# A change to a kernel

A Trainium2 kernel in Tile. Each change is traced through the code before it is run; then its result is given, and at the end why.

## The inputs

From the reference program:

~~~python
kernel_name = 'mk_conv_attn_hybrid_d2_conv_nchw128_a59702'
def setup_inputs(seed: int = 0):
    np.random.seed(seed)
    _w = jnp.asarray
    def _rec_inputs():
        import jax
        import jax.numpy as jnp
        _gk = jax.random.key(seed)
        x = -0.0006537 + 1.001 * jax.random.normal(jax.random.fold_in(_gk, 1), (8, 128, 48, 48), jnp.float32)
        return x
    x = _rec_inputs()
    def _L0_conv_setup():
        import jax, jax.numpy as jnp
        import numpy as np
        EMB = 16
        def _pos_table(side_len, d=EMB):
            pe = np.array([[p / np.power(10000.0, 2 * (j // 2) / d) for j in range(d)] if p != 0 else np.zeros(d) for p in range(side_len)])
            pe[1:, 0::2] = np.sin(pe[1:, 0::2])
            pe[1:, 1::2] = np.cos(pe[1:, 1::2])
            return jnp.asarray(pe, dtype=jnp.float32)
        def _pos_embeddings(side_len, d=EMB):
            t = _pos_table(side_len, d).reshape(d, side_len)
            px = jnp.broadcast_to(t[:, :, None], (d, side_len, side_len))
            py = jnp.broadcast_to(t[:, None, :], (d, side_len, side_len))
            return jnp.concatenate([px, py], axis=0)
        key = jax.random.key(seed)
        ks = jax.random.split(key, 7)
        B, C, S = (8, 128, 48)
        K = V = 128
        Cin = C + 2 * EMB
        sc = 0.02
        return {'x': jax.random.normal(ks[0], (B, C, S, S), dtype=jnp.float32), 'Wq': jax.random.normal(ks[1], (K, Cin), dtype=jnp.float32) * sc, 'bq': jax.random.normal(ks[2], (K,), dtype=jnp.float32) * sc, 'Wk': jax.random.normal(ks[3], (K, Cin), dtype=jnp.float32) * sc, 'bk': jax.random.normal(ks[4], (K,), dtype=jnp.float32) * sc, 'Wv': jax.random.normal(ks[5], (V, Cin), dtype=jnp.float32) * sc, 'bv': jax.random.normal(ks[6], (V,), dtype=jnp.float32) * sc}
    _L0_conv_all = _L0_conv_setup()
    _L0_conv_in = {k: v for k, v in _L0_conv_all.items() if k in ('Wq', 'bq', 'Wk', 'bk', 'Wv', 'bv', )}
    del _L0_conv_all
    def _L1_attn_setup():
        import jax, jax.numpy as jnp
        import numpy as np
        TEMPERATURE = 1.0
        key = jax.random.key(seed)
        x = jax.random.normal(key, (4, 4096, 128), dtype=jnp.float32)
        return {'x': x}
    _L1_attn_all = _L1_attn_setup()
    _L1_attn_in = {k: v for k, v in _L1_attn_all.items() if k in ()}
    del _L1_attn_all
    def _L1_ffn_setup():
        import jax, jax.numpy as jnp
        import numpy as np
        BN_EPS = 1e-05
        key = jax.random.key(seed)
        k1, k2, k3 = jax.random.split(key, 3)
        B, T, I, H = (64, 2048, 128, 128)
        x = jax.random.normal(k1, (B, T, I), dtype=jnp.float32)
        W = jax.random.normal(k2, (H, I), dtype=jnp.float32) * (1.0 / np.sqrt(I))
        V = jnp.linalg.qr(jax.random.normal(k3, (H, H), dtype=jnp.float32))[0]
        gamma = jnp.ones((H,), dtype=jnp.float32)
        beta = jnp.zeros((H,), dtype=jnp.float32)
        return {'x': x, 'W': W, 'V': V, 'gamma': gamma, 'beta': beta}
    _L1_ffn_all = _L1_ffn_setup()
    _L1_ffn_in = {k: v for k, v in _L1_ffn_all.items() if k in ('W', 'V', 'gamma', 'beta', )}
    del _L1_ffn_all
    return {
        "x": x,
        "L0_conv_Wq": _L0_conv_in["Wq"],
        "L0_conv_bq": _L0_conv_in["bq"],
        "L0_conv_Wk": _L0_conv_in["Wk"],
        "L0_conv_bk": _L0_conv_in["bk"],
        "L0_conv_Wv": _L0_conv_in["Wv"],
        "L0_conv_bv": _L0_conv_in["bv"],
        "L1_ffn_W": _L1_ffn_in["W"],
        "L1_ffn_V": _L1_ffn_in["V"],
        "L1_ffn_gamma": _L1_ffn_in["gamma"],
        "L1_ffn_beta": _L1_ffn_in["beta"],
    }
~~~

## The kernel

This version passes the check below. Parts that the changes do not touch are left out, as marked.

~~~python
import math
from collections import deque
from contextlib import ExitStack
from functools import partial
import numpy as np
import concourse.bass as bass
import concourse.tile as tile
from concourse import mybir
from concourse.bass import ds, ts
from concourse.masks import make_identity
from concourse._compat import with_exitstack
F32 = mybir.dt.float32
AF = mybir.ActivationFunctionType
ALU = mybir.AluOpType
AX = mybir.AxisListType
PSUM = bass.MemoryType.PSUM
DRAM = bass.MemoryType.DRAM
EMB = 16
NPE = 2 * EMB
GROUPS = 32
MASKED = -10000.0
SEGS = 96
SEG_GROUPS = 3
# ... lines 24 to 37 left out
    py = np.broadcast_to(t[:, None, :], (EMB, side, side))
# ... lines 39 to 41 left out
def general_path(ctx: ExitStack, tc: tile.TileContext, x, wq, bq, wk, bk, wv, bv, w_ffn, v_ffn, gamma, beta, pe, out):
    nc = tc.nc
    B, C, H, W = x.shape
    N = H * W
    P = 128
# ... lines 47 to 49 left out
    QC = 384
    NQ = N // QC
    QB = QC // P
    SCALE = 1.0 / math.sqrt(P)
    x_v = x.rearrange("b c h w -> b c (h w)")
    cpool = ctx.enter_context(tc.tile_pool(name="const", bufs=1))
    dpool = ctx.enter_context(tc.tile_pool(name="dram", bufs=1, space=DRAM))
    xs = cpool.tile([P, N, B], F32, tag="xs", name="xs")
    t2_d = dpool.tile([P, B, N], F32, tag="t2_d", name="t2_d")
    ident = cpool.tile([P, P], F32, tag="ident", name="ident")
# ... lines 60 to 64 left out
    stats = cpool.tile([P, B * NQ, 6], F32, tag="stats", name="stats")
    w1 = cpool.tile([P, P], F32, tag="w1", name="w1")
    w1T = cpool.tile([P, P], F32, tag="w1T", name="w1T")
    vT_f = cpool.tile([P, P], F32, tag="vT_f", name="vT_f")
    nc.scalar.dma_start(w1, w_ffn)
    gb = cpool.tile([P, 2], F32, tag="gb", name="gb")
# ... lines 71 to 77 left out
    with ExitStack() as actx:
        apool = actx.enter_context(tc.tile_pool(name="aconst", bufs=1))
        big = actx.enter_context(tc.tile_pool(name="big", bufs=1))
        big2 = actx.enter_context(tc.tile_pool(name="big2", bufs=2))
# ... lines 82 to 84 left out
        work = actx.enter_context(tc.tile_pool(name="work", bufs=2))
        small = actx.enter_context(tc.tile_pool(name="small", bufs=3))
# ... lines 87 to 91 left out
        def psum_t(name):
            return ps_t.tile([P, CH], F32, tag="t", name=name)
# ... lines 94 to 96 left out
        def load_x(b):
            xbuf[b] = big2.tile([P, N], F32, tag="x", name=f"x_{b}")
            for h in range(2):
                nc.sync.dma_start(xbuf[b][:, ts(h, N // 2)], x_v[b, :, ts(h, N // 2)])
        load_x(0)
        pe_sb = apool.tile([NPE + 1, N], F32, tag="pe", name="pe_sb")
# ... lines 103 to 140 left out
        tp = psum_t("tp_ffn")
# ... lines 142 to 183 left out
        def project(b):
            xn = xnbuf.pop(b)
            q = big.tile([P, N], F32, tag="q", name=f"q_{b}")
            k = big.tile([P, N], F32, tag="k", name=f"k_{b}")
            vT = big.tile([P, N], F32, tag="vT", name=f"vT_{b}")
            for n0 in range(0, N, CH):
                n = min(CH, N - n0)
                for j, dst, scale in ((0, q, SCALE), (1, k, 1.0), (2, vT, 1.0)):
                    ps = psum_s(f"pj_{b}_{n0}_{j}")
                    if j < 2:
                        nc.tensor.matmul(ps[:, :n], wT[:, j, :], xn[:, ds(n0, n)], start=True, stop=False)
                        nc.tensor.matmul(ps[:, :n], wpT[:, j, :], pe_sb[:, ds(n0, n)], start=False, stop=True)
                    else:
                        for m in range(0, n, P):
                            nc.tensor.matmul(ps[:, ds(m, P)], xn[:, ds(n0 + m, P)], wT[:, j, :], start=True, stop=False)
                            nc.tensor.matmul(ps[:, ds(m, P)], pe_sb[:, ds(n0 + m, P)], wpT[:, j, :], start=False, stop=True)
                    tmp = work.tile([P, CH], F32, tag="lr", name=f"lr_{b}_{n0}_{j}")
                    nc.scalar.activation(tmp[:, :n], ps[:, :n], AF.Copy, scale=0.01 * scale)
                    nc.vector.scalar_tensor_tensor(dst[:, ds(n0, n)], ps[:, :n], scale, tmp[:, :n], ALU.mult, ALU.max)
                    pop()
            pop(len(pend))
            return q, k, vT
        def causal_attention(b, q, k, vT):
# ... lines 207 to 228 left out
            def exponentials(i, ss, nm):
                cs = small.tile([P, 8], F32, tag="cs", name=f"cs_{b}_{i}")
                ps = []
# ... lines 232 to 240 left out
            def attend(i, ps, cs):
# ... lines 242 to 256 left out
                before = None
                for j in range(len(ch)):
# ... lines 259 to 262 left out
                    before = (j, pT)
# ... lines 264 to 271 left out
                on = work.tile([P, P], F32, tag="on", name=f"on_{b}_{i}")
                nc.vector.tensor_scalar_mul(on, o[:, 0:P], rl)
                return on
            def tail(i, on):
# ... lines 276 to 280 left out
                def tokens():
# ... lines 282 to 284 left out
                    st = small.tile([P, 6], F32, tag="st", name=f"st_{b}_{i}")
# ... lines 286 to 288 left out
                    rs = small.tile([P, 1], F32, tag="rs", name=f"rs_{b}_{i}")
                    rsqrt(small, rs, mv[:, 1:2], 1e-5, "l1")
                    c["mv"], c["rs"] = mv, rs
                def normed():
# ... lines 293 to 299 left out
            before = None
            for i in range(NB):
# ... lines 302 to 307 left out
                before = (i, *exponentials(i, ss, nm))
# ... lines 309 to 313 left out
        def full_attention(b, xhT, xh, done):
            xt = xbuf[b]
            LAG = 2
            def tail(j, o, acc):
# ... lines 318 to 329 left out
                def tokens():
# ... lines 331 to 333 left out
                    x2 = work.tile([P, QC], F32, tag="x2", name=f"x2_{b}_{j}")
                    nc.vector.tensor_copy(x2, tp[:, :QC])
                    mv = small.tile([P, QB, 2], F32, tag="mv2", name=f"mv2_{b}_{j}")
                    for g in range(QB):
                        st = small.tile([P, 6], F32, tag="st2", name=f"st2_{b}_{j}_{g}")
                        nc.vector.bn_stats(st, x2[:, ts(g, P)])
                        nc.vector.bn_aggr(mv[:, g, :], st)
                    rs = small.tile([P, QB], F32, tag="rs2", name=f"rs2_{b}_{j}")
                    rsqrt(small, rs, mv[:, :, 1], 1e-5, "l2")
                    c["x2"], c["mv"], c["rs"] = x2, mv, rs
                def normed():
                    x2 = c["x2"]
# ... lines 346 to 352 left out
                        nc.tensor.transpose(tp[:, ts(g, P)], c["x2"][:, ts(g, P)], ident)
# ... lines 354 to 359 left out
            for j in range(NQ):
                o = psum_o(f"o1_{b}_{j}")
                acc = work.tile([P, QC], F32, tag="acc", name=f"acc_{b}_{j}")
                ps = {}
# ... lines 364 to 391 left out
    LS = N // SEGS
    TS = 8 * LS
    TZ = CH // B
    with ExitStack() as rctx:
        rc = rctx.enter_context(tc.tile_pool(name="rconst", bufs=1))
# ... lines 397 to 433 left out
        for t in range(N):
# ... lines 435 to 447 left out
            if ss == TS - 1:
# ... lines 449 to 452 left out
                g, s0 = divmod(jj * TS // LS, SEGS // SEG_GROUPS)
# ... lines 454 to 457 left out
        self.steps, self.at, self.done = deque(steps), at, 0
class Stream:
    HOP = 0.15
    def __init__(self):
        self.now, self.chains = 0.0, []
        self.free = {"DVE": 0.0, "ACT": 0.0, "POOL": 0.0}
    def spend(self, cost, ready=0.0):
        self.now = max(self.now, ready) + cost
        return self.now
    def then(self, at, ops):
        for engine, us in ops:
            if engine:
                at = max(at + self.HOP, self.free[engine]) + us
# ... lines 471 to 474 left out
    def add(self, steps, after=0.0):
        chain = Chain(steps, self.now + after)
        self.chains.append(chain)
        return chain
# ... lines 479 to 484 left out
        chain.at = self.then(end, ops)
        work()
    def tick(self):
        for _ in range(2):
# ... lines 489 to 492 left out
    def advance(self, chain, done):
        while chain.done < done:
            self.run(chain)
    def finish(self, chain):
        while chain.steps:
            self.run(chain)
        self.now = max(self.now, chain.at)
@with_exitstack
def fast_path(ctx: ExitStack, tc: tile.TileContext, x, pe, w_ffn, out, x_tok, w_qkv, w_pos, v_t, gamma_beta, flag):
    nc = tc.nc
    B, C, H, W = x.shape
    N = H * W
    P = 128
# ... lines 506 to 508 left out
    QC = 384
    NQ = N // QC
    QB = QC // P
    SCALE = 1.0 / math.sqrt(P)
    US = 4 / 2400.0
    x_v = x.rearrange("b c h w -> b c (h w)")
    cpool = ctx.enter_context(tc.tile_pool(name="const", bufs=1))
    dpool = ctx.enter_context(tc.tile_pool(name="dram", bufs=1, space=DRAM))
    LS = N // SEGS
    SG = SEGS // SEG_GROUPS
    SJ = QC // LS
    wx = cpool.tile([P, LS, B, SEGS], F32, tag="wx", name="wx")
    t2_d = dpool.tile([SEG_GROUPS, P, LS, B, SG], F32, tag="t2_d", name="t2_d")
    LM = LS - 4
    posb_d = dpool.tile([P, NQ, 3, QC], F32, tag="posb_d", name="posb_d")
    SQ = 32
    R = P // SQ
    ident = cpool.tile([P, P], F32, tag="ident", name="ident")
# ... lines 527 to 531 left out
    stats = cpool.tile([P, B * NQ, 6], F32, tag="stats", name="stats")
    bound = cpool.tile([P, B], F32, tag="bound", name="bound")
    w1 = cpool.tile([P, P], F32, tag="w1", name="w1")
    w1T = cpool.tile([P, P], F32, tag="w1T", name="w1T")
    vT_f = cpool.tile([P, P], F32, tag="vT_f", name="vT_f")
    gb = cpool.tile([P, 2], F32, tag="gb", name="gb")
# ... lines 538 to 542 left out
    with ExitStack() as actx:
        apool = actx.enter_context(tc.tile_pool(name="aconst", bufs=1))
# ... lines 545 to 547 left out
        pbp = actx.enter_context(tc.tile_pool(name="pbp", bufs=2))
        tpool = actx.enter_context(tc.tile_pool(name="tpool", bufs=2))
        gpool = actx.enter_context(tc.tile_pool(name="gpool", bufs=3))
        qp = actx.enter_context(tc.tile_pool(name="qp", bufs=4))
        work = actx.enter_context(tc.tile_pool(name="work", bufs=2))
        work1 = actx.enter_context(tc.tile_pool(name="work1", bufs=1))
        small = actx.enter_context(tc.tile_pool(name="small", bufs=3))
        small2 = actx.enter_context(tc.tile_pool(name="small2", bufs=2))
# ... lines 556 to 560 left out
        def psum_t(name):
            return ps_t.tile([P, CH], F32, tag="t", name=name)
        holders = {}
        def chunk_tile(tag, name, holder=None, steps=0, bufs=2):
            if holder is not None:
                before = holders.setdefault(tag, deque([({}, 0)] * bufs))
                old, n = before.popleft()
                before.append((holder, steps))
                if "chain" in old:
                    st.advance(old["chain"], n)
            return (work if bufs == 2 else work1).tile([P, QC], F32, tag=tag, name=name)
# ... lines 572 to 574 left out
        def load_x(b, pieces=2):
            xbuf[b] = big.tile([P, N], F32, tag="x", name=f"x_{b}")
            for h in range(pieces):
                nc.sync.dma_start(xbuf[b][:, ts(h, N // pieces)], x_v[b, :, ts(h, N // pieces)])
        load_x(0, 3)
# ... lines 580 to 593 left out
        )
        shift = apool.tile([P, 1], F32, tag="shift", name="shift")
        nc.gpsimd.memset(shift, LN_SHIFT)
        wT = apool.tile([P, 3, P], F32, tag="wT", name="wT")
        pe_sb = [gpool.tile([P, N // 2], F32, tag="g", name=f"pe_{h}") for h in range(2)]
        wpT = tpool.tile([P, N // 2], F32, tag="t", name="wpT")[:, : 3 * P].rearrange("p (j c) -> p j c", j=3)
# ... lines 600 to 609 stand in the diff
            nc.vector.tensor_scalar_mul(s, s, 1.0 / P)
            nc.vector.tensor_scalar(w1, w1, s, None, ALU.subtract)
            tp = psum_t("tp_ffn")
            nc.tensor.transpose(tp[:, 0:P], w1, ident)
            nc.vector.tensor_copy(w1T, tp[:, 0:P])
        same = apool.tile([P, R, SQ], F32, tag="same", name="same")
        nc.gpsimd.memset(same, 0.0)
        for r in range(1 - R, R):
            nc.gpsimd.affine_select(
                out=same, in_=same, compare_op=ALU.not_equal, fill=1.0, base=r * SQ, pattern=[[0, R], [-1, SQ]], channel_multiplier=1
            )
        mine = apool.tile([P, NQ - 1, R, QB], F32, tag="mine", name="mine")
        nc.gpsimd.memset(mine, 1.0)
        nc.gpsimd.affine_select(
            out=mine, in_=mine, compare_op=ALU.is_ge, fill=0.0, base=0, pattern=[[0, NQ - 1], [-SQ, R], [0, QB]], channel_multiplier=1
        )
        nc.gpsimd.affine_select(
            out=mine, in_=mine, compare_op=ALU.is_ge, fill=0.0, base=SQ - 1, pattern=[[0, NQ - 1], [SQ, R], [0, QB]], channel_multiplier=-1
        )
        st = Stream()
# ... lines 630 to 633 left out
        def group_norm(b):
            xt = xbuf[b]
            c = {}
            def part1():
                gs = small2.tile([P, NQ, 6], F32, tag="gn_st", name=f"gn_st_{b}")
                for j in range(NQ):
                    nc.vector.bn_stats(gs[:, j, :], xt[:, ts(j, QC)])
# ... lines 641 to 643 left out
            def part2():
                mv = c["mv"]
                tp = psum_t(f"gn_m_{b}")
# ... lines 647 to 652 left out
                nc.vector.scalar_tensor_tensor(e, d, d, mv[:, 1:2], ALU.mult, ALU.add)
                c["mg"], c["e"] = mg, e
            def part3():
                tp = psum_t(f"gn_v_{b}")
                nc.tensor.matmul(tp[:, 0:1], grp, c["e"], start=True, stop=True)
                rs = small.tile([P, 1], F32, tag="gn_rs", name=f"gn_rs_{b}")
                rsqrt(small, rs, tp[:, 0:1], 1e-5, "gn")
# ... lines 660 to 666 stand in the diff
            pe_c = pe_sb[n // (NQ // 2)][: NPE + 1, ts(n % (NQ // 2), QC)]
            ps = psum_s(f"pb_{n}_{j}")
            if j < 2:
                nc.tensor.matmul(ps[:, :QC], wpT[: NPE + 1, j, :], pe_c, start=True, stop=True)
            else:
                for m in range(0, QC, P):
                    nc.tensor.matmul(ps[:, ds(m, P)], pe_c[:, ds(m, P)], wpT[: NPE + 1, j, :], start=True, stop=True)
            nc.scalar.copy(pos[0, n][:, j, :], ps[:, :QC])
# ... lines 675 to 687 stand in the diff
                    vals[b] = big.tile([P, N], F32, tag="vT", name=f"vT_{b}")
                    largest[b] = small2.tile([P, 2, NQ], F32, tag="largest", name=f"largest_{b}")
                mg, rs = norm_of[b]
                c["xn"] = chunk_tile("xn", f"xn_{b}_{n}", c, 4 + len(own))
                nc.vector.tensor_scalar(c["xn"], xbuf[b][:, cols], mg, rs, ALU.subtract, ALU.mult)
            def part(j):
                def f():
                    xn = c["xn"]
                    ps = psum_s(f"pj_{b}_{n}_{j}")
                    if j < 2:
                        nc.tensor.matmul(ps[:, :QC], wT[:, j, :], xn, start=True, stop=True)
                    else:
                        for m in range(0, QC, P):
                            nc.tensor.matmul(ps[:, ds(m, P)], xn[:, ds(m, P)], wT[:, j, :], start=True, stop=True)
                    z = chunk_tile("z", f"z_{b}_{n}_{j}")
                    nc.vector.tensor_add(z, ps[:, :QC], c["pb"][:, j, :])
                    if j == 0:
# ... lines 705 to 720 stand in the diff
            steps += [(part(j), QC * US, [("DVE", 0.0 if j < 2 else 4.5)]) for j in range(3)]
            c["chain"] = projected[b, n] = st.add(steps)
        def bounds(b):
            qk = small.tile([P, 2], F32, tag="qk", name=f"qk_{b}")
            nc.vector.tensor_reduce(qk, largest[b], AX.X, ALU.max)
            nc.vector.tensor_mul(bound[:, b : b + 1], qk[:, 0:1], qk[:, 1:2])
        def moments(y, name, tag):
            mv = small.tile([P, QB, 2], F32, tag=f"mv_{tag}", name=f"mv_{name}")
            for g in range(QB):
                s6 = small.tile([P, 6], F32, tag=f"st_{tag}", name=f"st_{name}_{g}")
                nc.vector.bn_stats(s6, y[:, ts(g, P)])
# ... lines 732 to 735 left out
        def root(ve, name, tag):
            rs = small.tile([P, QB], F32, tag=f"rs_{tag}", name=f"rs_{name}")
            nc.gpsimd.tensor_tensor(rs, ve, mhalf, ALU.pow)
            return rs
        def normalize(dst, y, mv, rs):
            for g in range(QB):
                nc.vector.tensor_scalar(dst[:, ts(g, P)], y[:, ts(g, P)], mv[:, g, 0:1], rs[:, g : g + 1], ALU.subtract, ALU.mult)
        def transposed(src, name):
            tp = psum_t(name)
            for g in range(QB):
                nc.tensor.transpose(tp[:, ts(g, P)], src[:, ts(g, P)], ident)
            return tp
        def turned_back(src, name):
            tp = psum_t(name)
            out_ap = tp[:, :QC].rearrange("p (a g r) -> p g a r", a=R, g=QB)
            for g in range(QB):
                nc.tensor.transpose(out_ap[:, g], src[:, ts(g, P)], ident)
            return tp
        def by_block(tile_ap):
            return tile_ap.rearrange("p (g a r) -> p a g r", a=R, g=QB)
# ... lines 756 to 758 left out
        class Causal:
# ... lines 760 to 762 left out
            def items():
                chunks = []
                for j in range(NQ):
                    others, own = list(range(QB * j)), list(range(QB * j, QB * (j + 1)))
# ... lines 767 to 807 left out
            def after(self, j, o):
# ... lines 809 to 814 left out
                at = st.then(st.now, [("ACT", 0.5)])
                y = t1p.tile([P, QC], F32, tag="t1t", name=f"t1t_{b}_{j}")
                nc.sync.dma_start(y, x_tok[b, j])
                def turn():
# ... lines 819 to 822 left out
                def sums():
# ... lines 824 to 826 left out
                    own = small.tile([P, R, QB], F32, tag="ownc", name=f"ownc_{b}_{j}")
                    nc.vector.tensor_mul(own.rearrange("p a g -> p (a g)"), tp[:, :k], mine[:, 0].rearrange("p a g -> p (a g)"))
                    ri = small.tile([P, QB], F32, tag="ric", name=f"ric_{b}_{j}")
                    nc.vector.tensor_reduce(ri, own.rearrange("p a g -> p g a"), AX.X, ALU.add)
                    nc.vector.reciprocal(ri, ri)
                    c["ri"] = ri
                def residual():
                    to = transposed(o_sb, f"oc_t_{b}_{j}")
                    for g in range(QB):
                        nc.vector.scalar_tensor_tensor(
                            y[:, ts(g, P)], to[:, ts(g, P)], c["ri"][:, g : g + 1], y[:, ts(g, P)], ALU.mult, ALU.add
# ... lines 838 to 840 left out
                def rooted():
                    c["rs"] = root(c["ve"], f"c{b}_{j}", "l1")
                def normed():
                    if j == 0:
                        x_hat[b] = (
                            big.tile([P, NB, P], F32, tag="xhT", name=f"xhT_{b}"), big.tile([P, N], F32, tag="xh", name=f"xh_{b}")
                        )
                    c["y"] = x_hat[b][0][:, QB * j : QB * (j + 1), :].rearrange("p g c -> p (g c)")
                    normalize(c["y"], t1_tok[b, j], c["mv"], c["rs"])
                def back():
                    tp = transposed(c["y"], f"tb_{b}_{j}")
                    nc.scalar.copy(x_hat[b][1][:, cols], tp[:, :QC])
                c["chain"] = normed_chunks[b, j] = st.add([
                    (turn, 0.0, [("DVE", 1.05)]),
                    (sums, 0.15, [("DVE", 0.55)]),
                    (residual, 0.35, [("DVE", 2.6)]),
                    (rooted, 0.0, [("POOL", 0.9)]),
                    (normed, 0.0, [("DVE", 1.1)]),
                    (back, 0.35, [("ACT", 0.5)]),
                ], max(at, st.free["DVE"]) + 0.2 - st.now)
        class Full:
            def __init__(self, b):
# ... lines 863 to 869 stand in the diff
                for j in range(NQ):
                    behind = list(range(j + 1, NQ))
                    ahead = [("direct", QB * n + g) for n in ([0] + behind if j == 0 else behind + [j]) for g in range(QB)]
                    turn = [("turned", i, g) for i in range(j) for g in range(QB)]
                    both = [((k + 0.5) / len(ahead), w) for k, w in enumerate(ahead)]
                    both += [((k + 0.5) / len(turn), w) for k, w in enumerate(turn)]
                    chunks.append([w for _, w in sorted(both, key=lambda e: e[0])])
                return listed(chunks)
            def load(self):
                i, j = self.pairs[len(self.loaded)]
                d, _ = self.stored[i, j]
                g = gpool.tile([P, R, QB, QB, SQ], F32, tag="g", name=f"g_{self.b}_{i}_{j}")
                for r in range(R):
                    nc.sync.dma_start(
                        g[ts(r, SQ)].rearrange("c a j m r -> c a (j m r)"),
# ... lines 885 to 891 stand in the diff
                        self.load()
            def turned(self, j, m, p, ready):
# ... lines 894 to 899 stand in the diff
                    t[:, :, :, g, :].rearrange("p b j r -> p j b r"), p.rearrange("p (j b r) -> p j b r", j=QB, b=R)
# ... lines 901 to 909 stand in the diff
                        self.tsum[j][:, n - j - 1, :], t.rearrange("p b j m r -> p (b j) (m r)"), AX.X, ALU.add
                    )
                    st.then(at, [("DVE", 1.35)])
                    del self.tiles[n]
            def begin(self, j, what, first):
                b = self.b
                if first and j == 0:
                    self.rows = small2.tile([P, NB, NQ], F32, tag="rows", name=f"rows_{b}")
                if j == 0:
                    st.finish(normed_chunks[b, what[1] // QB])
                if first and b + 1 < B:
                    if j == 1:
                        norm_chain[b + 1] = st.add(group_norm(b + 1))
                    if j == NQ - 2:
                        st.finish(norm_chain[b + 1])
                        project(b + 1, 0)
                self.prefetch()
# ... lines 927 to 932 stand in the diff
                xh = x_hat[b][1]
                s = psum_s(f"s1_{b}_{j}_{m}")
                nc.tensor.matmul(s[:, :QC], xh[:, ts(m, P)], xh[:, ts(j, QC)], start=True, stop=True)
                p = pp.tile([P, QC], F32, tag="p", name=f"p1_{b}_{j}_{m}")
                nc.scalar.activation(p, s[:, :QC], AF.Exp, bias=shift, accum_out=self.rows[:, m, j : j + 1])
                return p, st.then(st.spend(QC * US), [("ACT", 0.58)])
            def product(self, j, what, o, p, ready, first, last):
                xhT = x_hat[self.b][0]
                if what[0] == "turned":
                    i, g = what[1:]
                    out_ap = o[:, :QC].rearrange("p (m a r) -> p m a r", m=QB, a=R)
                    nc.tensor.matmul(out_ap, xhT[:, QB * i + g, :], p, start=first, stop=last)
                    if g == QB - 1:
                        self.used += 1
                else:
                    nc.tensor.matmul(o[:, :QC], xhT[:, what[1], :], p, start=first, stop=last)
                    st.then(ready, [("ACT", 0.2)])
                    if what[1] // QB > j:
                        self.turned(j, what[1], p, ready)
                st.spend(QC * US, ready)
            def after(self, j, o):
                b, rows, tsum = self.b, self.rows, self.tsum
                cols = ts(j, QC)
                c = {}
# ... lines 957 to 963 stand in the diff
                    n = NQ - 1 - j
                    if n:
                        tp = psum_t(f"ts_{b}_{j}")
                        k = n * R * QB
                        nc.tensor.matmul(
# ... lines 969 to 971 left out
                        own = small2.tile([P, NQ - 1, R, QB], F32, tag="own", name=f"own_{b}_{j}")
                        nc.vector.tensor_mul(
                            own[:, :n].rearrange("p n a g -> p (n a g)"), tp[:, :k], mine[:, :n].rearrange("p n a g -> p (n a g)")
                        )
                        more = small.tile([P, QB], F32, tag="more", name=f"more_{b}_{j}")
                        nc.vector.tensor_reduce(more, own[:, :n].rearrange("p n a g -> p g (n a)"), AX.X, ALU.add)
# ... lines 978 to 981 left out
                def residual():
                    tp = transposed(o_sb, f"of_t_{b}_{j}")
                    t2 = chunk_tile("t2", f"t2_{b}_{j}", c, 5 if last else 2, bufs=1)
                    for g in range(QB):
                        nc.vector.scalar_tensor_tensor(
                            t2[:, ts(g, P)], tp[:, ts(g, P)], c["ri"][:, g : g + 1], t1_tok[b, j][:, ts(g, P)], ALU.mult, ALU.add
                        )
# ... lines 989 to 1025 stand in the diff
                def keep(t2c):
                    g, s0 = divmod(j * SJ, SG)
# ... lines 1028 to 1033 stand in the diff
                            nc.sync.dma_start(out[g, :, :n, b, :], self.t2c[:, :n])
                        nc.sync.dma_start(t2_d[g, :, n:, b, :], self.t2c[:, n:])
                def back():
                    tp = turned_back(c["x2"], f"tx_{b}_{j}")
                    c["xc"] = chunk_tile("scale", f"xc_{b}_{j}", bufs=1)
                    nc.scalar.copy(c["xc"], tp[:, :QC])
                def statistics():
                    tp = psum_t(f"wx_{b}_{j}")
                    nc.tensor.matmul(tp[:, :QC], w1T, c["xc"], start=True, stop=True)
                    nc.vector.bn_stats(stats[:, b * NQ + j, :], tp[:, :QC])
# ... lines 1044 to 1049 stand in the diff
                        (normed, 0.0, [("DVE", 1.1)]),
                        (back, 0.35, [("ACT", 0.5)]),
                        (statistics, QC * US, [("DVE", 0.55), ("ACT", 0.85)]),
# ... lines 1053 to 1060 stand in the diff
                c["chain"] = st.add([
                    (sums, 0.15, [("DVE", 0.8)]),
                    (residual, 0.35, [("DVE", 3.2)]),
                    (rooted, 0.0, [("POOL", 0.9)]),
                    *steps,
# ... lines 1066 to 1080 stand in the diff
            part, items = Causal(b), Causal.items()
            if b:
                for k in range(QB):
                    stream.insert(len(stream) - 2 * QB + k + 1, (part, *items[k]))
                items = items[QB:]
            stream += [(part, *i) for i in items]
# ... lines 1087 to 1089 left out
        for n in range(len(stream) + LAG):
            if n < len(stream):
                part, j, what, first, last = stream[n]
                ready[n] = part.begin(j, what, first)
            if n >= LAG:
                part, j, what, first, last = stream[n - LAG]
                if first:
                    o[part, j] = psum_o(f"o_{n}")
                part.product(j, what, o[part, j], *ready.pop(n - LAG), first, last)
                if last:
                    part.after(j, o.pop((part, j)))
            st.tick()
        while st.chains:
            st.run(st.chains[0])
        order.close()
    WARM = 12
    G = SEG_GROUPS
    TZ = 2
    TO = [4] + [2] * (G - 1)
    assert LS * SEGS == N and WARM % TZ == 0 and LS % TO[0] == 0 and SG * B * TZ == CH
    with ExitStack() as rctx:
        rc = rctx.enter_context(tc.tile_pool(name="rconst", bufs=1))
# ... lines 1112 to 1142 left out
        def inputs(g, t):
            z = banks[g].popleft() if banks[g] else ps_z[g].tile([P, TZ, B, SG], F32, tag="z", name=f"z_{g}_{t}")
            s0 = g * SG
            if t >= 0:
                nc.vector.tensor_scalar(z, wx[:, t : t + TZ, :, s0 : s0 + SG], a, c, ALU.mult, ALU.add)
            else:
                before = wx[:, LS + t : LS + t + TZ]
# ... lines 1150 to 1156 left out
        for g in range(G):
# ... lines 1158 to 1160 left out
            warm.append(rc.tile([P, B, SG], F32, tag=f"warm_{g}", name=f"warm_{g}"))
# ... lines 1162 to 1202 left out
def conv_attn_hybrid_kernel(ctx: ExitStack, tc: tile.TileContext, args, laid):
# ... lines 1204 to 1206 left out
    x, w_ffn, pe, out = (args[i] for i in (0, 7, 11, 12))
# ... lines 1208 to 1215 left out
def kernel(**inputs):
# ... lines 1217 to 1220 left out
    for name in _INS:
        a = np.ascontiguousarray(inputs[name])
        arrays[f"in_{name}_dram"] = a
        args.append(nc.dram_tensor(f"in_{name}_dram", a.shape, mybir.dt.from_np(a.dtype), kind="ExternalInput").ap())
    shape = arrays["in_x_dram"].shape
    args.append(nc.inline_tensor(position_rows(shape[2]), name="position_rows").ap())
    B, C, H, W = shape
# ... lines 1228 to 1236 left out
    for name, a in more.items():
        arrays[f"in_{name}_dram"] = a = np.ascontiguousarray(a)
        laid.append(nc.dram_tensor(f"in_{name}_dram", a.shape, mybir.dt.from_np(a.dtype), kind="ExternalInput").ap())
    G, L = SEG_GROUPS, H * W // SEGS
    args.append(nc.dram_tensor("out_0_dram", (G, C, L, B, SEGS // G), F32, kind="ExternalOutput").ap())
# ... lines 1242 to 1245 left out
~~~

## The check

Each version is built for the chip and then run in the instruction-level simulator with its race detector on. The run must end, and the outputs must be finite and agree with the reference within bounds. A version can fail by a data race, a semaphore race, a deadlock, NaN or inf, wrong values, a read of memory that it has not written, or a refusal by the build. The simulator fills memory that was never written with NaN and refuses most reads of bytes that still belong to an earlier tile. Tile gives a tile its slot at its first write; tiles of one tag take their slots in the order in which the code first writes them, while other ready work may be reordered; a deadlock over slots is found when the kernel is built.

## Change 1, to the kernel above

~~~diff
--- before.py
+++ after.py
@@ -600,10 +600,10 @@
         nc.scalar.dma_start(wpT[: NPE + 1], w_pos)
         nc.scalar.dma_start(pe_sb[0][: NPE + 1, :], pe[:, : N // 2])
         nc.scalar.dma_start(wT, w_qkv)
-        nc.scalar.dma_start(pe_sb[1][: NPE + 1, :], pe[:, N // 2 :])
-        nc.scalar.dma_start(w1, w_ffn)
-        nc.scalar.dma_start(vT_f, v_t)
-        nc.scalar.dma_start(gb, gamma_beta)
+        nc.sync.dma_start(pe_sb[1][: NPE + 1, :], pe[:, N // 2 :])
+        nc.sync.dma_start(w1, w_ffn)
+        nc.sync.dma_start(vT_f, v_t)
+        nc.sync.dma_start(gb, gamma_beta)
         def ffn_weights():
             s = small.tile([P, 1], F32, tag="gn_d", name="w_sum")
             nc.vector.tensor_reduce(s, w1, AX.X, ALU.add)
@@ -660,7 +660,7 @@
                 norm_of[b] = c["mg"], rs
             return [(part1, 0.0, [("DVE", 3.6)]), (part2, 0.15, [("DVE", 0.6)]), (part3, 0.15, [("DVE", 0.15), ("POOL", 0.9)])]
         keys, vals, queries, largest, projected = {}, {}, {}, {}, {}
-        pos = {}
+        pos, pos_loads = {}, {}
         def positions(n, j):
             if j == 0:
                 pos[0, n] = pbp.tile([P, 3, QC], F32, tag="pb", name=f"pb_0_{n}")
@@ -675,13 +675,17 @@
             if j == 2:
                 nc.sync.dma_start(posb_d[:, n], pos[0, n])
         def load_positions(b, n):
-            if 0 < b < B:
+            def f():
                 pos[b, n] = pbp.tile([P, 3, QC], F32, tag="pb", name=f"pb_{b}_{n}")
                 nc.sync.dma_start(pos[b, n], posb_d[:, n])
+            if 0 < b < B:
+                pos_loads[b, n] = st.add([(f, 0.0, [])], st.free["DVE"] - st.now)
         def project(b, n):
             cols = ts(n, QC)
             c = {}
             def normed():
+                if (b, n) in pos_loads:
+                    st.finish(pos_loads[b, n])
                 c["pb"] = pos.pop((b, n))
                 if n == 0:
                     keys[b] = big.tile([P, N], F32, tag="k", name=f"k_{b}")
@@ -705,16 +709,17 @@
                         queries[b, n] = qp.tile([P, QC], F32, tag="q", name=f"q_{b}_{n}")
                     dst = (queries[b, n], keys[b][:, cols], vals[b][:, cols])[j]
                     nc.vector.scalar_tensor_tensor(dst, z, 0.01, z, ALU.mult, ALU.max)
-                    if j < 2:
-                        nc.vector.tensor_reduce(
-                            largest[b][:, j, n : n + 1], dst, AX.X, ALU.max, apply_absolute_value=True
-                        )
-                    else:
+                    c[j] = dst
+                    if j == 2:
+                        for i in range(2):
+                            nc.vector.tensor_reduce(
+                                largest[b][:, i, n : n + 1], c[i], AX.X, ALU.max, apply_absolute_value=True
+                            )
                         load_positions(*divmod(b * NQ + n + 2, NQ))
                         if n + 1 < EARLY:
                             project(b, n + 1)
                         if n == NQ - 1 and b + 1 < B:
-                            load_x(b + 1)
+                            st.add([(partial(load_x, b + 1), 0.0, [])], 5.0)
                 return f
             own = [] if (b, n) in pos or b else [(partial(positions, n, j), QC * US, [("ACT", 0.5)]) for j in range(3)]
             steps = own + [(normed, 0.0, [("DVE", 0.75)])]
@@ -863,7 +868,7 @@
                 self.b = b
                 self.tsum, self.tiles, self.stored, self.loaded = {}, {}, {}, {}
                 self.pairs = [(i, j) for j in range(NQ) for i in range(j)]
-                self.used = 0
+                self.used, self.to_store = 0, deque()
             @staticmethod
             def items():
                 chunks = []
@@ -885,7 +890,14 @@
                         d.rearrange("(a c) b f -> b c a f", a=R)[r],
                     )
                 self.loaded[i, j] = g
+            def store(self):
+                j, n, t, at = self.to_store.popleft()
+                d = dpool.tile([P, R, QB * QB * SQ], F32, tag=f"e_{j}_{n}", name=f"e_{self.b}_{j}_{n}")
+                nc.sync.dma_start(d, t.rearrange("p b j m r -> p b (j m r)"))
+                self.stored[j, n] = d, max(at, st.now)
             def prefetch(self):
+                while self.to_store and self.to_store[0][3] <= st.now:
+                    self.store()
                 n = len(self.loaded)
                 if n < len(self.pairs) and n < self.used + 3 and self.pairs[n] in self.stored:
                     if self.stored[self.pairs[n]][1] + 6.0 <= st.now:
@@ -894,6 +906,8 @@
                 b = self.b
                 n, g = divmod(m, QB)
                 if g == 0:
+                    if len(self.to_store) > 1:
+                        self.store()
                     self.tiles[n] = tpool.tile([P, R, QB, QB, SQ], F32, tag="t", name=f"t_{b}_{j}_{n}")
                 t = self.tiles[n]
                 nc.vector.transpose(
@@ -901,9 +915,7 @@
                 )
                 at = st.then(ready, [("DVE", 0.57)])
                 if g == QB - 1:
-                    d = dpool.tile([P, R, QB * QB * SQ], F32, tag=f"e_{j}_{n}", name=f"e_{b}_{j}_{n}")
-                    nc.sync.dma_start(d, t.rearrange("p b j m r -> p b (j m r)"))
-                    self.stored[j, n] = d, at
+                    self.to_store.append((j, n, t, at))
                     if j not in self.tsum:
                         self.tsum[j] = small2.tile([P, NQ - 1, R * QB], F32, tag="tsum", name=f"tsum_{b}_{j}")
                     nc.vector.tensor_reduce(
@@ -927,6 +939,8 @@
                 if what[0] == "turned":
                     i, g = what[1:]
                     while (i, j) not in self.loaded:
+                        while self.pairs[len(self.loaded)] not in self.stored:
+                            self.store()
                         self.load()
                     return self.loaded[i, j][:, :, g, :, :].rearrange("p a m r -> p m a r"), 0.0
                 m = what[1]
@@ -957,7 +971,7 @@
                 o_sb = chunk_tile("o", f"of_{b}_{j}", c, 2)
                 nc.scalar.copy(o_sb, o[:, :QC])
                 at = st.then(st.now, [("ACT", 0.5)])
-                last = b == B - 1 and j == NQ - 1
+                last = b == B - 1 and j >= NQ - 2
                 def sums():
                     dn = small.tile([P, QB], F32, tag="dn", name=f"dn_{b}_{j}")
                     nc.vector.tensor_reduce(dn, rows[:, QB * j : QB * (j + 1), : j + 1], AX.X, ALU.add)
@@ -989,37 +1003,37 @@
                     c["t2"] = t2
                     c["mv"], c["ve"] = moments(t2, f"f{b}_{j}", "l2")
                     if not last:
-                        c["tt"] = chunk_tile("turn", f"tt_{b}_{j}", c, 3, bufs=1)
+                        c["tt"] = chunk_tile("turn", f"tt_{b}_{j}", c, 4, bufs=1)
                         nc.vector.transpose(
                             c["tt"].rearrange("p (k g r) -> p g k r", k=R, g=QB), t2.rearrange("p (g k c) -> p g k c", g=QB, k=R)
                         )
                 def rooted():
                     c["rs"] = root(c["ve"], f"f{b}_{j}", "l2")
-                    if not last:
-                        c["t2_d"] = dpool.tile([P, QC], F32, tag=f"t2m_{j % 2}", name=f"t2m_{b}_{j}")
-                        d = c["t2_d"].rearrange("(k c) (a f) -> a c k f", c=SQ, a=R)
-                        for r in range(R):
-                            nc.sync.dma_start(d[r], c["tt"][ts(r, SQ)].rearrange("c (k f) -> c k f", k=R))
                 def spread():
-                    c["rs_d"] = dpool.tile([1, QC], F32, tag=f"rs_{j % 2}", name=f"rs_{b}_{j}")
-                    d = c["rs_d"].rearrange("o (a g r) -> (o g) a r", a=R, g=QB)
-                    for g in range(QB):
-                        nc.sync.dma_start(d[g], c["rs"][:, g : g + 1])
+                    c["rs_d"] = dpool.tile([QB, P], F32, tag=f"rs_{j % 2}", name=f"rs_{b}_{j}")
+                    nc.sync.dma_start(c["rs_d"].rearrange("g p -> p g"), c["rs"])
+                    c["t2_d"] = dpool.tile([P, QC], F32, tag=f"t2m_{j % 2}", name=f"t2m_{b}_{j}")
+                    d = c["t2_d"].rearrange("(k c) (a f) -> a c k f", c=SQ, a=R)
+                    for r in range(R):
+                        nc.sync.dma_start(d[r], c["tt"][ts(r, SQ)].rearrange("c (k f) -> c k f", k=R))
                 def fetch():
-                    c["t2x"] = chunk_tile("t2x", f"t2x_{b}_{j}", c, 6, bufs=1)
+                    c["t2x"] = chunk_tile("t2x", f"t2x_{b}_{j}", c, 7, bufs=1)
                     nc.sync.dma_start(c["t2x"], c["t2_d"])
-                    c["scale"] = chunk_tile("scale", f"scale_{b}_{j}", c, 7, bufs=1)
-                    nc.sync.dma_start(c["scale"], c["rs_d"][0].partition_broadcast(P))
+                    c["scale"] = chunk_tile("scale", f"scale_{b}_{j}", c, 6, bufs=1)
+                    nc.sync.dma_start(c["scale"], c["rs_d"].rearrange("g p -> (g p)").partition_broadcast(P))
                 def product():
                     keep(c["t2x"])
                     st.then(st.now, [("ACT", 0.85)])
                     tp = psum_t(f"wx_{b}_{j}")
                     nc.tensor.matmul(tp[:, :QC], w1T, c["t2x"], start=True, stop=True)
-                    w = c["scale"]
-                    nc.vector.tensor_mul(w, tp[:, :QC], w)
-                    nc.vector.bn_stats(stats[:, b * NQ + j, :], w)
+                    nc.vector.tensor_mul(
+                        c["t2x"].rearrange("p (a g r) -> p a g r", a=R, g=QB),
+                        tp[:, :QC].rearrange("p (a g r) -> p a g r", a=R, g=QB), by_block(c["scale"]),
+                    )
+                    nc.vector.bn_stats(stats[:, b * NQ + j, :], c["t2x"])
                 def stored():
-                    nc.scalar.copy(wx[:, :, b, ts(j, SJ)], c["scale"].rearrange("p (s l) -> p l s", l=LS))
+                    store()
+                    nc.scalar.copy(wx[:, :, b, ts(j, SJ)], c["t2x"].rearrange("p (s l) -> p l s", l=LS))
                 def normed():
                     c["x2"] = chunk_tile("t2x", f"x2_{b}_{j}", bufs=1)
                     normalize(c["x2"], c["t2"], c["mv"], c["rs"])
@@ -1028,6 +1042,8 @@
                     if s0 == 0:
                         self.t2c = work1.tile([P, LS, SG], F32, tag="t2c", name=f"t2c_{b}_{g}")
                     nc.scalar.copy(self.t2c[:, :, ds(s0, SJ)], t2c.rearrange("p (s l) -> p l s", l=LS))
+                def store():
+                    g, s0 = divmod(j * SJ, SG)
                     if s0 + SJ == SG:
                         n = 0 if g else LM
                         if n:
@@ -1044,6 +1060,7 @@
                     nc.scalar.copy(wx[:, :, b, ts(j, SJ)], tp[:, :QC].rearrange("p (s l) -> p l s", l=LS))
                 def keep_last():
                     keep(turned_back(c["t2"], f"tk_{b}_{j}")[:, :QC])
+                    store()
                 if last:
                     steps = [
                         (keep_last, 0.35, [("ACT", 0.5)]),
@@ -1053,8 +1070,8 @@
                     ]
                 else:
                     steps = [
-                        (spread, 0.0, [("", 3.2)]),
-                        (fetch, 0.0, [("", 3.2)]),
+                        (spread, 0.0, [("", 10.0)]),
+                        (fetch, 0.0, [("", 9.0)]),
                         (product, QC * US, [("DVE", 1.0)]),
                         (stored, 0.0, [("ACT", 0.85)]),
                     ]
@@ -1066,15 +1083,18 @@
                 ], max(at, st.free["DVE"]) + 0.2 - st.now)
         norm_chain = {}
         st.add([(ffn_weights, 0.3, [("DVE", 0.5)])], 30.0)
+        for i in range(12):
+            tp = psum_t(f"idle_{i}")
+            nc.tensor.matmul(tp[:, :P], ident, ident, start=True, stop=True)
         for j in range(3):
             positions(0, j)
         gn = st.add(group_norm(0))
         st.advance(gn, 2)
         positions(1, 0)
         st.finish(gn)
+        project(0, 0)
         for j in range(1, 3):
-            positions(1, j)
-        project(0, 0)
+            st.add([(partial(positions, 1, j), QC * US, [("ACT", 0.5)])], 4.0)
         LAG = 3
         stream = []
         for b in range(B):
~~~

### Trace

1. Hunks in order.
 - Four loads (`pe_sb[1]`, `w1`, `vT_f`, `gb`) move from the scalar queue to the sync queue.
 - `load_positions` becomes a chain, finished in `normed`.
 - The `largest` reductions move into part 2, and `load_x` is delayed by 5.0.
 - Stores of turned tiles (tag "t") go through `to_store`.
 - `last` covers `j >= NQ - 2` of the last batch.
 - `tt`, `t2x` and `scale` get new step counts; `rs_d` becomes `[QB, P]`; the product goes into `t2x`.
 - `keep` is split into `keep` and `store`. The spread and fetch delays go from 3.2 and 3.2 to 10.0 and 9.0.
 - Twelve idle matmuls use tag "t" of `ps_t`. `positions(1, 1..2)` become chains.

2. Queues. Are the moved loads unordered against `ffn_weights`? Each is a tile write followed by tile reads, and Tile generates the semaphores. The Trainium skill says DMAs from SP and ACT run on the same 16 engines, so only issue time moves. Nothing is lost here.

3. `load_positions`. Part 2 of (b, n) requests flat index b·6+n+2 (NQ = 2304/384 = 6). `normed` runs `st.finish(pos_loads[b, n])` before `pos.pop((b, n))`, so the name exists. `posb_d[:, n]` is written by `positions(n, 2)`, traced in batch 0. Closed.

4. `c[j] = dst` keeps the query and key views until part 2. With the key j as 0 or 1 and other keys strings, nothing collides. Queries rotate over 4 `qp` slots, and both reductions come before `project(b, n + 1)`. Closed.

5. `positions(1, 1)` and `positions(1, 2)` now start 4.0 later, and `project(0, 1)` may be added from part 2 of (0, 0). `normed` pops `pos[0, 1]`, after which `positions(1, j)` would find no name. The order depends on `tick` and on `EARLY`, which are left out, so nothing rests on it.

6. `to_store`. Tag "t" in `tpool` has 2 slots. A third tile at g = 0 sees `len(self.to_store) > 1` and stores the oldest first, so its read is traced before the new write. `begin` calls `self.store()` until the needed pair is in `stored`; stores come in the order they were made, and each pair (i, j) was queued by an earlier chunk. Closed.

7. `rs_d`. `c["rs"]` is [128, 3], written to "g p -> p g" and read back flat as 384 values in g, p order. `t2x` is in (a g r) order. `by_block` reads "(g a r)" as p a g r, matching both other views. Shapes are [128, 4, 3, 32] throughout. The multiply has one PSUM input (`tp`) and one SBUF input, which is legal.

8. Step counts of an ordinary chain: sums 1, residual 2, rooted 3, spread 4, fetch 5, product 6, stored 7. `tt` is last read in spread (4), `scale` in product (6), `t2x` in stored (7). The counts match. Between ordinary chunks, `fetch` of j advances chain j−1 to 7 before taking the one `t2x` slot.

9. Is the same true for a `last` chunk? Its steps are sums, residual, rooted, keep_last, normed, back, statistics. `c["x2"] = chunk_tile("t2x", f"x2_{b}_{j}", bufs=1)` passes no holder, so it advances nothing; `xc` in tag "scale" likewise. Only `t2` advances the previous chain, to 2, and `o` the one before that, also to 2. So in batch 7 chain 3 (ordinary) is not completed by chain 4 (now last).

10. Timing in the Stream model. QC·US is 0.64. Chunk 4 has 6 direct items (two matmuls, 1.28) and 12 turned ones (0.64): about 15.4, with chain matmuls about 16.5. From `after(3)` at time 0: the chain starts at about 0.85, sums to 2, residual to 6, rooted to 7.5 or later (the turned transposes of chunk 4 share DVE). Spread issues at about 8, fetch at about 18, product at about 27.5 or later.
 Chain 4 starts at about 17.4; with the same work and less DVE contention, keep_last falls at about 25, normed at about 26.5, back at about 28 or before. Fetch of 3 therefore precedes normed of 4, and product of 3 follows keep_last of 4, most likely back of 4 too.

11. First consequence. In that order `x2_7_4` wants the single `t2x` slot while `t2x_7_3` still has accessors traced later (product and stored of chunk 3). Its first write waits for them. The transposes in `back` of chunk 4 read `x2_7_4` and make the first write of `tx_7_4`, tag "t" in `ps_t`. `wx_7_3` in product of chunk 3 has the same tag and is written later in the code, so it comes after `tx_7_4`. Cycle: `x2_7_4` waits for the release of `t2x_7_3`, that for `wx_7_3`, that for `tx_7_4`, that for `x2_7_4`.

12. Second consequence, if product of 3 falls between keep_last and normed of 4. SJ = 16 and SG = 32. `keep_last` of j = 4 has g, s0 = 2, 0 and rebinds `self.t2c`. `keep` of j = 3 (g, s0 = 1, 16) then writes into group 2's tile, and `store` of j = 3 sends that tile to `t2_d[1]`. Finite but wrong values. Previously only j = 5 was `last`, and chunk 4 shares group 2 with it, with delays of 3.2 and 3.2 against about 13.4 for chunk 5.

13. Idle matmuls: `ident` is both operands and the output is 128 columns of a PSUM tile, never read. Each tile's only accessor is its matmul, so slots free again.

14. Weighing. The fault is the overtaking of chain 3 by chain 4 in the last batch. It depends on modelled times within a few microseconds and on the unseen body of `tick`. If back of 4 precedes product of 3, the build finds a slot cycle, ahead of any wrong value; a narrower overtaking, by keep_last of 4 alone, gives wrong values. A deadlock is forecast, with wrong values second.

Verdict before the run: it deadlocks (chance of passing: 36 in 100).

### Result

The version deadlocked.

~~~text
DeadlockException: Deadlock detected!
Tile x2_7_4_13967 (needed by I-13968, InstTensorScalarPtr from kernel.py::747) is waiting for a slot of tag 't2x' of pool 'work1' (bufs=1); all of that tag's slots are held by t2x_7_3_13909.
If the tiles on a line above must be live at the same time, raise bufs= for their tag or give some of them another tag.
  line 1262, in kernel: with tile.TileContext(nc) as tc:
~~~

## Trying a fix

Steps 9 and 11 found it: `x2_7_4` asks for the one `t2x` slot without a holder while `t2x_7_3` is unfinished. Taking it first in `keep_last`, with a holder, also closes step 12's `t2c` mix-up; `xc` gets its holder likewise.

~~~diff
--- before.py
+++ after.py
@@ -1036,5 +1036,4 @@
                     nc.scalar.copy(wx[:, :, b, ts(j, SJ)], c["t2x"].rearrange("p (s l) -> p l s", l=LS))
                 def normed():
-                    c["x2"] = chunk_tile("t2x", f"x2_{b}_{j}", bufs=1)
                     normalize(c["x2"], c["t2"], c["mv"], c["rs"])
                 def keep(t2c):
@@ -1052,5 +1051,5 @@
                 def back():
                     tp = turned_back(c["x2"], f"tx_{b}_{j}")
-                    c["xc"] = chunk_tile("scale", f"xc_{b}_{j}", bufs=1)
+                    c["xc"] = chunk_tile("scale", f"xc_{b}_{j}", c, 7, bufs=1)
                     nc.scalar.copy(c["xc"], tp[:, :QC])
                 def statistics():
@@ -1060,4 +1059,5 @@
                     nc.scalar.copy(wx[:, :, b, ts(j, SJ)], tp[:, :QC].rearrange("p (s l) -> p l s", l=LS))
                 def keep_last():
+                    c["x2"] = chunk_tile("t2x", f"x2_{b}_{j}", c, 6, bufs=1)
                     keep(turned_back(c["t2"], f"tk_{b}_{j}")[:, :QC])
                     store()
~~~

`keep_last` of chunk 4 now runs chain 3 through `stored`, step 7, before it touches `t2c`, PSUM or `t2x`. Chunk 5 runs chain 4 through `back`, step 6, and `xc` through `statistics`, step 7; both chains have seven steps, so no count overruns. No tile is added. The nested advance resembles the one in `fetch`, though the body of `run` is left out. A fault hidden behind the deadlock remains the main risk. Chance of passing: 85 in 100.

The patched version passed the check.

The build now ends without the slot cycle and the check passes; the patched version was not run on a chip. The patch cures the fault. It puts the end of chain 3 before `keep_last` of chain 4, an order that `self.t2c` needs as well. It does so only where `fetch` of chunk 3 has already run, as the modelled times of step 10 have it, since the request advances only the chain that last took the slot with a holder. That second hazard and the holder on `xc` were not tested alone. The use of `fetch` as a model for the nested advance guessed at `run`, left out.

## Why change 1 failed

The rule given for the check, that tiles of one tag get slots at first write, in code order, decides only together with a second condition: a remaining use of the old tile, here `t2x_7_3`, must wait behind work that needs the new tile, `x2_7_4`. In the starting kernel the same line had no holder, but only j = 5 was `last`. Its chain is added as the stream ends, where `st.run(st.chains[0])` drains the oldest chain first, so chunk 4's chain most likely ended first (`tick` and `run` are partly left out).

On a chip. The build stops while the instructions are being ordered, so no program exists and nothing reaches a chip.

The trace in hindsight. Steps 8, 9 and 10 decided it and hold: the step counts 4, 6 and 7, the requests without a holder, and 7.68 + 7.68 = 15.36 for the items of chunk 4. Step 9's "to 2" for `t2` is right for chunk 4 only: `5 if last else 2` makes chunk 5 advance chain 4 to 5. Step 4 overlooked that `c[2]` is set too; the reductions read only `c[0]` and `c[1]`.

Step 10 rested on modelled times and the unseen `tick`; the message bears out that `fetch` of 3 came before `normed` of 4. It does not show whether `product` of 3 followed `back` of 4, which stays likely. Step 11's second half, through tag "t", stays likely, since the message does not name it.

Step 5's doubt is settled: emission reached the end of the `TileContext`, so `positions(1, 1)` and `positions(1, 2)` found `pos[0, 1]` before `normed` popped it.

Step 12's wrong values were not run. In the patched version `keep_last` takes the `t2x` slot first, so, if `fetch` of 3 has run by then, chain 3 ends before `self.t2c` is rebound.

To carry over. When a change lets a chain with shorter delays follow one with longer delays, or lengthens the modelled delays, check every tile tag that both use against its number of slots: a request without a holder does not finish the earlier chain, so the remaining uses of the old tile may be emitted after the new first write. The build deadlocks if one of those uses must wait behind work that needs the new tile and no other slot of the tag can come free.
